# A change to a kernel

A Trainium2 kernel in raw Bass. Each change is traced through the code before it is run; then its result is given, and at the end why.

## The inputs

From the reference program:

~~~python
kernel_name = 'mk_gps_d1_gnn_r8_8e0326'
~~~

The reference program's inputs, by name, type and shape:

~~~text
x: float32 [384, 1024]
src: int32 [6528]
dst: int32 [6528]
edge_type_5: int32 [6528]
L0_gnn_edge_type_weights: float32 [4]
L0_gnn_wq: float32 [1024, 1024]
L0_gnn_bq: float32 [1024]
L0_gnn_wk: float32 [1024, 1024]
L0_gnn_bk: float32 [1024]
L0_gnn_wv: float32 [1024, 1024]
L0_gnn_bv: float32 [1024]
L0_gnn_wiq: float32 [1024, 1024]
L0_gnn_biq: float32 [1024]
L0_gnn_wik: float32 [1024, 1024]
L0_gnn_bik: float32 [1024]
L0_gnn_wiv: float32 [1024, 1024]
L0_gnn_biv: float32 [1024]
L0_gnn_wo: float32 [1024, 1024]
L0_gnn_bo: float32 [1024]
L0_mix_Wqkv: float32 [1024, 3072]
L0_mix_W1: float32 [64, 64]
L0_mix_b1: float32 [64]
L0_mix_W2: float32 [64, 1]
L0_mix_b2: float32 [1]
L0_mix_Wout: float32 [1024, 1024]
L0_mix_bout: float32 [1024]
L0_ffn_q_node_w: float32 [15, 1024]
L0_ffn_q_node_b: float32 [15]
L0_ffn_q_w1: float32 [16, 1024, 64]
L0_ffn_q_b1: float32 [16, 64]
L0_ffn_q_w2: float32 [16, 64, 1024]
L0_ffn_q_b2: float32 [16, 1024]
L0_ffn_k_node_w: float32 [15, 1024]
L0_ffn_k_node_b: float32 [15]
L0_ffn_k_w1: float32 [16, 1024, 64]
L0_ffn_k_b1: float32 [16, 64]
L0_ffn_k_w2: float32 [16, 64, 1024]
L0_ffn_k_b2: float32 [16, 1024]
L0_ffn_v_node_w: float32 [15, 1024]
L0_ffn_v_node_b: float32 [15]
L0_ffn_v_w1: float32 [16, 1024, 64]
L0_ffn_v_b1: float32 [16, 64]
L0_ffn_v_w2: float32 [16, 64, 1024]
L0_ffn_v_b2: float32 [16, 1024]
~~~

## The kernel

This version passes the check below. Parts that the changes do not touch are left out, as marked.

~~~python
from contextlib import ExitStack
import concourse.bass as bass
from concourse import mybir
F32 = mybir.dt.float32
F32R = mybir.dt.float32r
BF16 = mybir.dt.bfloat16
I32 = mybir.dt.int32
ALU = mybir.AluOpType
ACT = mybir.ActivationFunctionType
AX_X = mybir.AxisListType.X
P = 128
N = 384
D = 1024
NT = N // P
KT = D // P
MB = 256
GROUPS = D // MB
DH = 64
HG = MB // DH
E = 6528
ET = E // P
LEAVES = 16
EPS = 1e-5
BIG = 1e30
ATT_SCALE = DH ** -0.5
FFN_SCALE = D ** -0.5
C_BQKV, C_BIQ, C_BIK, C_BIV, C_B1, C_MB1, C_MB2, C_ETW, C_NB = 0, 24, 32, 40, 48, 72, 73, 74, 78
C_ZERO = C_NB + 48
PP = C_ZERO + 2
U_GNN = 6 * GROUPS
U_OUT = U_GNN + 3 * GROUPS
U_FFN = U_OUT + 2 * GROUPS
UNITS = U_FFN + 6 * GROUPS
U_SORT = U_FFN + GROUPS
U_DEEP = U_FFN + 2
U_STAGE = [U_SORT + GROUPS * s for s in range(5)]
U_FIRST, U_SECOND = [U_STAGE[0], U_STAGE[3]], [U_STAGE[1], U_STAGE[2], U_STAGE[4]]
BRANCH = (1, 0, 2)
U_K0, U_A0, U_Q0 = 0, 1, 2
def mix_v(g):
    return 3 + 6 * g
def chain_unit(u):
    return U_A0 if u == 0 else mix_v((u - 1) // 3) + (1, 2, 4)[(u - 1) % 3] if u < 10 else mix_v(3) + u - 9
ON_POOL = (U_A0, mix_v(0), mix_v(0) + 1, U_GNN + 4, U_GNN + 5, U_GNN + 7, U_GNN + 8, U_GNN + 10, U_GNN + 11, U_OUT + 1)
def w_slot(n):
    return n % 4 if n >= U_SORT else n % 2
def raw_slot(n):
    return n % 2 if n < U_DEEP else (n - U_DEEP) % 4
def raw_turn(n):
    return sum(raw_slot(u) == raw_slot(n) for u in range(n)) + 1
def lo_turn(n):
    return sum((u in ON_POOL) == (n in ON_POOL) for u in range(n))
LN_FILLS = 2 * NT
WO_END = (1, 4, 7, 8)
PRE = LN_FILLS
class Index:
    def __init__(self, base, it=None, step=0):
        self.base, self.it, self.step = base, it, step
    def __add__(self, k):
        return Index(self.base + k, self.it, self.step)
    def value(self, times=1, plus=0):
        fixed = self.base * times + plus
        return fixed if self.it is None else self.it * (self.step * times) + fixed
    def slot(self, k):
        assert self.step % k == 0
        return self.base % k
    def turn(self, k):
        assert self.step % k == 0
        return Index(self.base // k, self.it, self.step // k)
class Steps:
    def __init__(self, eng, sem):
        self.eng, self.sem, self.n, self.it, self.per = eng, sem, 0, None, 0
    def begin(self, it, per):
        self.base, self.it, self.per = self.n, it, per
    def end(self, turns):
        assert self.n - self.base == self.per, (self.n - self.base, self.per)
        self.n, self.it = self.base + self.per * turns, None
    def done(self, ins):
        self.n += 1
        ins.then_inc(self.sem, 1)
        self.eng.wait_ge(self.sem, self.n if self.it is None else self.it * self.per + self.n)
def fill_of(n):
    late = n.base >= U_FFN
    return Index(2 * n.base + PRE + (LN_FILLS - 2 * GROUPS if late else 0), n.it, 2 * n.step)
OUT_FILL0 = fill_of(Index(U_SORT)).value()
PAIRS = NT + GROUPS - 1
MOVING = PAIRS - 2
ROWS = PAIRS * P
LAST = ((0, 0), (1, 0), (0, 1), (1, 1), (2, 0), (2, 1))
FILL_AT = U_K0 + 8
T_MIX0 = 0
def t_mix(g, k):
    return Index(T_MIX0 + 14 * g.base + k, g.it, 14 * g.step)
T_GNN0 = 14 * GROUPS
def t_gnn(g, h, t):
    return Index(T_GNN0 + 14 * g.base + 3 * h + t + h // 2)
def t_inv(g, pair):
    return Index(T_GNN0 + 14 * g.base + 7 * pair + 6)
T_FFN0 = T_GNN0 + 14 * GROUPS
def hi_turn(f):
    r = f - T_GNN0
    return f if r < 0 else f - 2 * (r // 14) - (r % 14 > 6)
PV_MIX0 = 0
def pv_hid(g, m):
    return Index(PV_MIX0 + 6 * g.base + m)
def pv_mix(g, h):
    return Index(PV_MIX0 + 2 + 6 * g.base + h)
PV_GNN0 = PV_MIX0 + 6 * GROUPS
def pv_gnn(g, h):
    return Index(PV_GNN0 + 4 * g.base + h, g.it, 4 * g.step)
PV_NODE = PV_GNN0 + 4 * GROUPS
PV_SEL = PV_NODE + 2
def s_of(kind, g, h, t):
    return Index((0 if kind == "mix" else 12 * GROUPS) + 12 * g.base + 3 * h + t, g.it, 12 * g.step)
S_FFN0 = 24 * GROUPS
def o_turn(o):
    b = o.base
    return b - PV_GNN0 + 4 * GROUPS + 1 if b >= PV_GNN0 else 4 * (b // 6) + b % 6 - 1
KEY_TILES = (ET + 3) // 4
KEY_SPLIT = KEY_TILES // 2
PR = 6
TTR_START = 3.0e38
def program(nc, x, wstream, ecols, erows, pp_in, table, w1m, w2m, bo, bout, nodes, leaf_b, krow, xn, x1d, hs, yk, yq, out):
    with ExitStack() as ctx:
        def sb(name, shape, dt):
            return ctx.enter_context(nc.sbuf_tensor(name, shape, dt))
        def region(name, kib, *layouts):
            made = []
            for layout in layouts:
                with ExitStack() as s:
                    made.append([s.enter_context(nc.sbuf_tensor(n, sh, dt)) for n, sh, dt in layout])
            sb(name, [P, int(kib * 256)], F32)
            return made
        def sem(name):
            return ctx.enter_context(nc.semaphore(name))
        ident = sb("ident", [P, P], F32)
        pp = sb("pp", [P, PP], F32)
        raw = sb("raw", [P, 2, KT * MB], F32)
        act3 = [P, KT, N]
        T_X, T_Q, T_K, T_V = 0, KT, 2 * KT, 3 * KT
        slots01, pad, tile8 = 2 * KT * MB, 1024, KT * N
        to_x, to_q, to_k, to_v = (slots01 + pad + i * tile8 for i in range(4))
        (w4_hi,), (_, act_hi), (_, w1_raw, w1_hi, w1_lo, row_e), (_, mask01), (_, mask0, diag, erow_i, erow), (_, key_a), \
            (_, oTm_hi, oTg_hi, y_acc, node_raw, node_both, neg_leaf, nsel, dec, lev1, lev2, lev3, sel,
             counts, before, rowf, starts, groupf, pidx, chosen, places, digits, sums, gapped, gapf, khigh, kmid, ones_b, tri_b), \
            (_, hq_win, iota, idxf, meta, selT_q, selW2), (_, h_tmp), (_, raw2, xg2), (vf_hi, _, pTf_hi, _, kf_hi, qf_hi, hT_hi, hT_lo), (_, pf_ring) = region(
                "region_hi", 68,
                [("w4_hi", [P, 4 * KT, MB], F32R)],
                [("hi_to_x", [P, to_x], F32), ("act_hi", [P, 4 * KT, N], F32R)],
                [("hi_to_pad", [P, slots01], F32), ("w1_raw", [P, 3 * DH], F32), ("w1_hi", [P, 3 * DH], F32R),
                 ("w1_lo", [P, 3 * DH], F32R), ("row_e", [HG, N], F32)],
                [("hi_to_pad2", [P, slots01], F32), ("mask01", [P, 2, N], F32)],
                [("hi_to_v", [P, to_v], F32), ("mask0", [P, NT, N], F32), ("diag", [P, 2, P], F32),
                 ("erow_i", [P, 2, ET], I32), ("erow", [P, 2, ET], F32)],
                [("hi_to_k3", [P, to_k], F32), ("key_a", [P, 4 * KEY_SPLIT * P], F32)],
                [("hi_to_x2", [P, to_x], F32), ("oTm_hi", act3, F32R), ("oTg_hi", act3, F32R), ("y_acc", [P, NT, D], F32),
                 ("node_raw", [P, KT, 48], F32), ("node_both", [P, KT, 96], F32R),
                 ("neg_leaf", [P, D], BF16), ("nsel", [P, N], BF16),
                 ("dec", [P, NT, 3, LEAVES], F32), ("lev1", [P, NT * 3, 2], F32), ("lev2", [P, NT * 3, 4], F32),
                 ("lev3", [P, NT * 3, 8], F32), ("sel", [P, NT * 3, LEAVES], F32),
                 ("counts", [P, NT * 3, 2, GROUPS], BF16), ("before", [P, NT * 3, GROUPS], F32),
                 ("rowf", [P, NT * 3], F32), ("starts", [P, 3, GROUPS], F32), ("groupf", [P, 3 * PAIRS, GROUPS], F32),
                 ("pidx", [P, PAIRS], F32), ("chosen", [P, 2, 3, PAIRS], F32), ("places", [P, 3, MOVING], F32),
                 ("digits", [P, 2, 3, MOVING], F32), ("sums", [P, 2], F32),
                 ("gapped", [P, NT, GROUPS], F32), ("gapf", [P, NT], F32), ("khigh", [P, NT], F32), ("kmid", [P, NT], F32),
                 ("ones_b", [P, P], BF16), ("tri_b", [P, P], BF16)],
# ... lines 167 to 174 left out
        (w4_lo,), (_, act_lo), (_, hid, w2bd, eidx, ew), (_, mask2, rinv), \
            (_, key_b), (_, ecol_i, ecol, ekey, edup, etmp, tri, junk), (_, oTm_lo, oTg_lo, bo_b, bout_b), (_, hc, oh, selx), (_, win2_hi, win2_lo), (_, raw3, b_raw1), (_, win2v_lo), \
            (vf_lo, _, pTf_lo, _, kf_lo, qf_lo, xg01, selT_k, selT_v, selW) = region(
                "region_lo", 68,
                [("w4_lo", [P, 4 * KT, MB], F32R)],
                [("lo_to_x", [P, to_x], F32), ("act_lo", [P, 4 * KT, N], F32R)],
                [("lo_to_pad", [P, slots01], F32), ("hid", [P, 2, N], F32), ("w2bd", [P, 2, HG], F32),
                 ("eidx", [P, ET], I32), ("ew", [P, ET], F32)],
                [("lo_to_pad2", [P, slots01], F32), ("mask2", [P, N], F32), ("rinv", [P, NT, 2, DH], F32)],
                [("lo_to_k3", [P, to_k], F32), ("key_b", [P, E - 4 * KEY_SPLIT * P], F32)],
                [("lo_to_v_half", [P, to_v + tile8 // 2], F32), ("ecol_i", [P, 3, ET], I32), ("ecol", [P, 3, ET], F32),
                 ("ekey", [P, ET], F32), ("edup", [P, ET], F32), ("etmp", [P, ET], F32), ("tri", [P, P], F32), ("junk", [P, 4, P], BF16)],
                [("lo_to_x2", [P, to_x], F32), ("oTm_lo", act3, F32R), ("oTg_lo", act3, F32R), ("bo_b", [P, D], F32),
                 ("bout_b", [P, D], F32)],
                [("lo_to_q", [P, to_q], F32), ("hc", [P, 2, N], F32), ("oh", [P, 3, NT, N], BF16), ("selx", [P, NT * 3, P], BF16)],
                [("lo_to_w2", [P, to_q + 2 * N], F32), ("win2_hi", [P, KT, P], F32R), ("win2_lo", [P, KT, P], F32R)],
                [("lo_to_k2", [P, to_k], F32), ("raw3", [P, KT * MB], F32), ("b_raw1", [P, D], F32)],
                [("lo_to_k4", [P, to_k + KT * MB], F32), ("win2v_lo", [P, KT, P], F32R)],
                [("vf_lo", [P, NT, D], F32R), ("rest_of_slots01_lo", [P, slots01 + pad - NT * D], F32), ("pTf_lo", [P, NT, N], F32R),
                 ("rest_of_x_lo", [P, (KT - NT) * N], F32), ("kf_lo", act3, F32R), ("qf_lo", act3, F32R),
                 ("xg01", [P, 2, D], F32), ("selT_k", [P, NT, P], F32R), ("selT_v", [P, NT, P], F32R), ("selW", [P, 2, P], F32R)])
        xg = [xg01[:, 0, :], xg01[:, 1, :], xg2[:, :]]
        raws = [raw[:, 0, :], raw[:, 1, :], raw2[:, :], raw3[:, :]]
        w4_hi_half, w4_lo_half = (a[:, :, :].rearrange("p a b -> p (a b)").rearrange("p (q m) -> p q m", m=512)
                                  for a in (w4_hi, w4_lo))
        w_hi, w_lo = ([a[:, s * KT:(s + 1) * KT, :] for s in range(4)] for a in (w4_hi, w4_lo))
        mask8 = [mask01[:, 0, :], mask01[:, 1, :], mask2[:, :]]
        (q_st, q_lo, k_st, v_st), (x1, b2_st, b1_st, b_raw0), (xrows, _, win2v_hi) = region(
                "region_heads", 24,
                [("q_st", [P, 2, 2, N], F32R), ("q_lo", [P, 2, 2, N], F32R), ("k_st", [P, 2, 2, N], F32R),
                 ("v_st", [P, NT, HG, 2, DH], F32R)],
                [("x1", [P, NT, D], F32), ("b2_st", [P, D], F32R), ("b1_st", [P, D], F32R), ("b_raw0", [P, D], F32)],
                [("xrows", act3, F32), ("heads_to_raw", [P, 2 * D], F32), ("win2v_hi", [P, KT, P], F32R)])
        b1_by_group = b1_st[:, :].rearrange("p (g m) -> p g m", m=MB)
        node_hi, node_lo = node_both[:, :, 0:48], node_both[:, :, 48:96]
        bias_at = [(b_raw0, b1_st, 0), (b_raw1, b2_st, 0), (b_raw0, b2_st, 64), (b_raw1, b1_st, 64), (b_raw0, b2_st, 64)]
        selT = [selT_k, selT_q, selT_v]
        v_hi, v_lo = v_st[:, :, :, 0, :], v_st[:, :, :, 1, :]
        (nat,), (o_acc,), (y_ring,), (out_sb,) = region(
            "region_nat", 12, [("nat", [P, NT, D], F32)], [("o_acc", act3, F32)],
            [("y_ring", [P, NT, D], F32)],
            [("out_sb", [P, NT, D], F32)])
        (x_sb,), (p_ring, pT_hi, pT_lo), (xT_hi, xT_lo, h_nat) = region(
            "region_x", 18, [("x_sb", [P, NT, D], F32)],
            [("p_ring", [P, PR, N], F32), ("pT_hi", [P, NT, N], F32R), ("pT_lo", [P, NT, N], F32R)],
            [("xT_hi", [P, 2, KT, P], F32R), ("xT_lo", [P, 2, KT, P], F32R), ("h_nat", [P, 2, MB], F32)])
        win_hi, win_lo = ([[a[:, 0, :, :], a[:, 1, :, :], b[:, :, :]] for b in two]
                          for a, two in ((xT_hi, (win2_hi, win2v_hi)), (xT_lo, (win2_lo, win2v_lo))))
        win_sel = [[selW[:, 0, :], selW[:, 1, :], b] for b in (selW2[:, :], selT_k[:, 0, :])]
        y_rows = [[y_ring[:, t, :] for t in range(NT)], xg]
        route = sb("route", [P, 5 * NT + 2], I32)
        idx_k, idx_v, at_k, gap_q, rank_q = (route[:, NT * i:NT * i + NT] for i in range(5))
        packed = route[:, 5 * NT:5 * NT + 2]
        small = sb("small", [P, 160], F32)
        nbias, esum, rsum = small[:, 0:PR], small[:, PR:2 * PR], small[:, 2 * PR:3 * PR]
        alpha, nalpha = small[:, 18:30], small[:, 30:42]
        rowneg, rowsum, rowinv, halfb2 = (small[:, c:c + 1] for c in range(42, 46))
        w8, wtmp, wtmp2 = small[:, 48:52], small[:, 52:56], small[:, 56:60]
        mv = small[:, 60:66].rearrange("p (t c) -> p t c", c=2)
        ve, nmr, rstd, ntmp = (small[:, 66 + 3 * i:69 + 3 * i] for i in range(4))
        steps = small[:, 18:25]
        stats = small[:, 80:152].rearrange("p (t c) -> p t c", t=NT)
        def bank(name):
            return ctx.enter_context(nc.psum_tensor(name, [P, 512], F32))
        with ExitStack() as alias:
            y_bank = alias.enter_context(nc.psum_tensor("y_bank", [P, 2 * NT, 512], F32))
        s_bank = [bank(f"s_bank{i}") for i in range(3)]
        t_bank = [bank(f"t_bank{i}") for i in range(2)]
        g_bank = [bank(f"g_bank{i}") for i in range(2)]
        o_bank = bank("o_bank")
        tri_bank = s_bank[2][:, 0:P]
        h_bank = [[g_bank[f], g_bank[1 - f], s_bank[2]] for f in range(2)]
        wo_bank = [s_bank, [t_bank[0], t_bank[1], o_bank]]
        ln_bank = [[g_bank, s_bank[1:3], t_bank], [g_bank, s_bank[1:3], g_bank]]
        x_in, small_in = [sem(f"x_in{t}") for t in range(NT)], sem("small_in")
        resid_in = sem("resid_in")
        w1_in, node_in = sem("w1_in"), sem("node_in")
        table_set, table_in, edge_out = sem("table_set"), sem("table_in"), sem("edge_out")
        raw_in = [sem(f"raw_in{s}") for s in range(4)]
        consts_ready = sem("consts_ready")
        w_hi_ready, w_lo_ready, w_lo_pool = sem("w_hi_ready"), sem("w_lo_ready"), sem("w_lo_pool")
        o_half = sem("o_half")
        g_full = sem("g_full")
        g_hi = sem("g_hi")
        g_free = sem("g_free")
        s_full = sem("s_full")
        e_in = sem("e_in")
        e_done = sem("e_done")
        p_ready = sem("p_ready")
        t_full, t_hi = sem("t_full"), sem("t_hi")
        t_free = sem("t_free")
        o_full = sem("o_full")
        o_free = sem("o_free")
        key_ready, key_free = sem("key_ready"), sem("key_free")
        erow_in, erow_ready, krow_out = sem("erow_in"), sem("erow_ready"), sem("krow_out")
        key_in = [sem(f"key_in{s}") for s in range(2)]
        soft_a, soft_v = sem("soft_a"), sem("soft_v")
        ln_v, ln_a = sem("ln_v"), sem("ln_a")
        wo_full, ln_root = sem("wo_full"), sem("ln_root")
        half_ready = sem("half_ready")
        row_v, row_a_sem = sem("row_v"), sem("row_a_sem")
        w1_ready = sem("w1_ready")
        split_done = sem("split_done")
        inv_ready = sem("inv_ready")
        node_ready, node_hi_ready, sel_ready = sem("node_ready"), sem("node_hi_ready"), sem("sel_ready")
        sel_taken = sem("sel_taken")
        leaf_ready = sem("leaf_ready")
        bias_zeroed, nsel_ready = sem("bias_zeroed"), sem("nsel_ready")
        b_in, b_hi, b_lo = ([sem(f"{n}{k}") for k in range(5)] for n in ("b_in", "b_hi", "b_lo"))
        b1_masked = {k: sem(f"b1_masked{k}") for k in (0, 3)}
        route_set, sort_set, counts_ready, counted = sem("route_set"), sem("sort_set"), sem("counts_ready"), sem("counted")
        selx_ready, oh_ready, meta_ready = sem("selx_ready"), sem("oh_ready"), sem("meta_ready")
        inv_full, idx_ready, rows_ready = sem("inv_full"), sem("idx_ready"), sem("rows_ready")
        rows_filled, xn_out, x1_out, x1_in = sem("rows_filled"), sem("xn_out"), sem("x1_out"), sem("x1_in")
        xg_in = [sem(f"xg_in{t}") for t in range(NT)]
        x_full, x_a, x_v = sem("x_full"), sem("x_a"), sem("x_v")
        xT_hi_ready, xT_ready, sw_ready = sem("xT_hi_ready"), sem("xT_ready"), sem("sw_ready")
        st_full, st_done = sem("st_full"), sem("st_done")
        hn_out, hw_in = sem("hn_out"), [sem(f"hw_in{part}") for part in range(2)]
        hn_full, hn_ready = sem("hn_full"), sem("hn_ready")
        h_full, h_ready = sem("h_full"), sem("h_ready")
        hT_full, hT_hi_ready, hT_ready = sem("hT_full"), sem("hT_hi_ready"), sem("hT_ready")
        y_full, y_act, y_dve = sem("y_full"), sem("y_act"), sem("y_dve")
        yq_out, back_in = sem("yq_out"), [sem(f"back_in{t}") for t in range(NT)]
        bt_full, bt_hi, bt_ready = sem("bt_full"), sem("bt_hi"), sem("bt_ready")
        yk_out, k_in = sem("yk_out"), [sem(f"k_in{t}") for t in range(NT)]
        vf_hi_ready, vf_ready = sem("vf_hi_ready"), sem("vf_ready")
        out_ready, out_done = sem("out_ready"), sem("out_done")
        dve_step, act_step, pool_step = sem("dve_step"), sem("act_step"), sem("pool_step")
        block = ctx.enter_context(nc.Block())
        def flat(a):
            return a.rearrange("p a b -> p (a b)")
        def load_packed(engine, which):
            return nc.values_load(packed[0:1, which:which + 1], engines=(engine,), min_val=0, max_val=4 ** (3 * MOVING) - 1,
                                  skip_runtime_bounds_check_because="twelve digits of two bits")
        def digit(value, f, p, most):
            return nc.s_assert_within((value >> (2 * (MOVING * f + p - 1))) & 3, 0, most,
                                      skip_runtime_bounds_check_because="the sort clamps each digit")
        def tile_at(tiles, f, p):
            if p in (0, PAIRS - 1):
                return slice(0, P) if p == 0 else slice((NT - 1) * P, N)
            return bass.ds(digit(tiles, f + 1, p, NT - 1) * P, P)
        def next_bias(col, s, it):
            return Index(col + 2, it, 4) if s == 0 else Index(col + 4, it, C_ZERO - (col + 4))
        @block.sync
        def _(sp):
            for t in range(NT):
                sp.dma_start(x_sb[:, t, :], x[t * P:(t + 1) * P, :]).then_inc(x_in[t], 16)
            for s in range(2):
                sp.dma_start(raw[:, s, :], wstream[s]).then_inc(raw_in[s], 16)
            sp.wait_ge(erow_ready, 1)
            sp.dma_start(krow.rearrange("(p e) -> p e", p=P), erow[:, 0, :]).then_inc(krow_out, 16)
            sp.wait_ge(krow_out, 16)
# ... lines 328 to 330 left out
            for n in range(2, UNITS):
                if n == FILL_AT:
# ... lines 333 to 335 left out
                elif n >= U_DEEP + 4:
                    sp.wait_ge(w_lo_pool if n - 4 in ON_POOL else w_lo_ready, lo_turn(n - 4) + 1)
                elif n - 2 in ON_POOL:
                    sp.wait_ge(w_lo_pool, lo_turn(n - 2) + 1)
                else:
                    sp.wait_ge(w_lo_ready, lo_turn(n - 2) + 1)
                sp.dma_start(raws[raw_slot(n)], wstream[n]).then_inc(raw_in[raw_slot(n)], 16)
            sp.wait_ge(x1_out, 16 * NT)
            sp.wait_ge(h_full, 2 * PAIRS)
            for t in range(NT):
                sp.dma_start(x1[:, t, :], x1d[t * P:(t + 1) * P, :]).then_inc(x1_in, 16)
            for i, (t, half) in enumerate(LAST):
                cols = slice(half * 512, half * 512 + 512)
                sp.wait_ge(out_ready, i + 1)
                sp.dma_start(out[t * P:(t + 1) * P, cols], out_sb[:, t, cols]).then_inc(out_done, 16)
            sp.wait_ge(out_done, 16 * 2 * NT)
        @block.gpsimd
        def _(pool):
            own = Steps(pool, pool_step)
            def split_lo(n):
                pool.wait_ge(w_hi_ready, n + 1)
                to = w_slot(n)
                nc.gpsimd.tensor_tensor(flat(w_lo[to][:, :, :]), raws[raw_slot(n)], flat(w_hi[to][:, :, :]),
                                        ALU.subtract).then_inc(w_lo_pool, 1)
            own.done(nc.gpsimd.memset(ident[:, :], 0.0))
            nc.gpsimd.affine_select(out=ident[:, :], in_=ident[:, :], compare_op=ALU.not_equal, fill=1.0, base=0,
                                    pattern=[[-1, P]], channel_multiplier=1).then_inc(consts_ready, 1)
            nc.gpsimd.memset(w1_raw[:, :], 0.0)
            own.done(nc.gpsimd.memset(w2bd[:, :, :], 0.0))
            for a in range(2):
                r = slice(a * DH, (a + 1) * DH)
                pool.dma_start(w1_raw[r, DH:2 * DH], w1m).then_inc(w1_in, 16)
                for m in range(2):
                    pool.dma_start(w2bd[r, m, 2 * m + a:2 * m + a + 1], w2m).then_inc(w1_in, 16)
            nc.gpsimd.memset(q_lo[:, :, :, :].bitcast(F32), 0.0).then_inc(consts_ready, 1)
            own.done(nc.gpsimd.memset(tri[:, :], 1.0))
            nc.gpsimd.affine_select(out=tri[:, :], in_=tri[:, :], compare_op=ALU.is_gt, fill=0.0, base=0,
                                    pattern=[[1, P]], channel_multiplier=-1).then_inc(consts_ready, 1)
            own.done(nc.gpsimd.memset(mask0[:, :, :], -BIG))
            pool.wait_ge(erow_in, 16)
            own.done(nc.gpsimd.tensor_copy(erow[:, :, :], erow_i[:, :, :]))
            own.done(nc.gpsimd.tensor_scalar(erow[:, 0, :], erow[:, 0, :], float(N), None, ALU.mult))
            nc.gpsimd.tensor_tensor(erow[:, 0, :], erow[:, 0, :], erow[:, 1, :], ALU.add).then_inc(erow_ready, 1)
            pool.wait_ge(raw_in[0], 16)
            pool.wait_ge(ln_v, 2 * NT)
            nc.gpsimd.tensor_copy(flat(w_hi[0][:, :, :]), raw[:, 0, :]).then_inc(w_hi_ready, 1)
            split_lo(U_A0)
            pool.wait_ge(soft_v, 3)
            own.done(nc.gpsimd.tensor_scalar(diag[:, 0, :], ident[:, :], -1.0, BIG, ALU.add, ALU.mult))
            own.done(nc.gpsimd.tensor_scalar(diag[:, 1, :], ident[:, :], w8[:, 3:4], None, ALU.mult))
            for t in range(NT):
                last = nc.gpsimd.tensor_tensor(mask0[:, t, t * P:(t + 1) * P], diag[:, 0, :], diag[:, 1, :],
                                               ALU.add)
            own.done(last)
            pool.dma_start(table.rearrange("(t p m) a -> p t (m a)", t=NT, p=P), mask0[:, :, :]) \
                .then_inc(table_set, 16)
            code = ecol[:, 2, :]
            own.done(nc.gpsimd.tensor_scalar(etmp[:, :], code, 1.0, 4.0, ALU.is_lt, ALU.mult))
            own.done(nc.gpsimd.tensor_tensor(etmp[:, :], etmp[:, :], code, ALU.add))
            own.done(nc.gpsimd.tensor_scalar(etmp[:, :], etmp[:, :], -1.0, 0.0, ALU.add, ALU.max))
            own.done(nc.gpsimd.tensor_scalar(etmp[:, :], etmp[:, :], 3.0, None, ALU.min))
            own.done(nc.gpsimd.tensor_scalar(ew[:, :], etmp[:, :], 0.0, w8[:, 0:1], ALU.is_equal, ALU.mult))
            for k in range(1, 4):
                own.done(nc.gpsimd.tensor_scalar(code, etmp[:, :], float(k), w8[:, k:k + 1], ALU.is_equal, ALU.mult))
                own.done(nc.gpsimd.tensor_tensor(ew[:, :], ew[:, :], code, ALU.add))
            pool.wait_ge(row_v, 2)
            split_lo(mix_v(0))
            split_lo(mix_v(0) + 1)
            pool.wait_ge(key_free, KEY_TILES)
            own.done(nc.gpsimd.tensor_scalar(edup[:, :], edup[:, :], 0.0, float(2 * N * N), ALU.is_gt, ALU.mult))
            own.done(nc.gpsimd.tensor_tensor(ekey[:, :], ekey[:, :], edup[:, :], ALU.add))
            own.done(nc.gpsimd.tensor_copy(eidx[:, :], ekey[:, :]))
            pool.wait_ge(table_set, 16)
            for e in range(ET):
                nc.gpsimd.indirect_dma_start(table, bass.IndirectOffsetOnAxis(ap=eidx[:, e:e + 1], axis=0),
                                             ew[:, e:e + 1], None, bounds_check=N * N - 1, oob_is_err=False) \
                  .then_inc(edge_out, 16)
                pool.wait_ge(edge_out, 16 * (e + 1))
            pool.wait_ge(g_full, fill_of(Index(mix_v(3) + 1)).value())
            for t in range(NT):
                pool.dma_start(mask8[t], table[t * P * N:(t + 1) * P * N, :].rearrange("(p m) a -> p (m a)", p=P)) \
                    .then_inc(table_in, 16)
            def split_mix(c):
                both = slice(2 * c, 2 * c + 2)
                own.done(nc.gpsimd.tensor_copy(oTm_hi[:, both, :], o_acc[:, both, :]))
                nc.gpsimd.tensor_tensor(oTm_lo[:, both, :], o_acc[:, both, :], oTm_hi[:, both, :],
                                        ALU.subtract).then_inc(split_done, 1)
            def split_gnn(gi):
                pool.wait_ge(t_free, t_inv(Index(gi), 1).value(1, 3))
                both = slice(2 * gi, 2 * gi + 2)
                for k in range(2 * gi, 2 * gi + 2):
                    last = nc.gpsimd.tensor_scalar(o_acc[:, k, :], o_acc[:, k, :], pp[:, C_BIV + k:C_BIV + k + 1],
                                                   None, ALU.add)
                own.done(last)
                own.done(nc.gpsimd.tensor_copy(oTg_hi[:, both, :], o_acc[:, both, :]))
                if gi == GROUPS - 1:
                    pool.wait_ge(w_lo_ready, lo_turn(U_OUT + 4) + 1)
                nc.gpsimd.tensor_tensor(oTg_lo[:, both, :], o_acc[:, both, :], oTg_hi[:, both, :], ALU.subtract) \
                  .then_inc(split_done, 1)
            pool.wait_ge(o_free, 1 + PV_GNN0)
            pool.wait_ge(g_full, fill_of(Index(U_GNN)).value())
            split_mix(0)
            split_mix(1)
            split_lo(U_GNN + 4)
            split_mix(2)
            split_mix(3)
            for n in (U_GNN + 5, U_GNN + 7, U_GNN + 8, U_GNN + 10, U_GNN + 11):
                split_lo(n)
            pool.wait_ge(g_full, fill_of(Index(U_GNN + 11)).value())
            for t in range(NT):
                pool.dma_start(y_acc[:, t, :], x[t * P:(t + 1) * P, :]).then_inc(resid_in, 16)
            pool.dma_start(bo_b[:, :], bo.partition_broadcast(P)).then_inc(resid_in, 16)
            pool.dma_start(bout_b[:, :], bout.partition_broadcast(P)).then_inc(resid_in, 16)
            split_gnn(0)
            split_lo(U_OUT + 1)
            split_gnn(1)
            pool.wait_ge(w_lo_ready, lo_turn(U_OUT + 2) + 1)
            split_gnn(2)
            pool.wait_ge(g_full, fill_of(Index(U_OUT)).value())
            pool.dma_start(node_raw[:, :, :], nodes).then_inc(node_in, 16)
            pool.wait_ge(o_free, pv_gnn(Index(GROUPS - 1), HG - 1).value(1, 2))
            def bias_rows(k):
                raw_b, _, base = bias_at[k]
                pool.dma_start(raw_b[base:base + LEAVES, :], leaf_b[k]).then_inc(b_in[k], 16)
            for k in (0, 3, 1, 2):
                bias_rows(k)
            split_gnn(3)
            pool.wait_ge(s_full, S_FFN0)
            for a in (b2_st[:, :], b1_st[:, :]):
                nc.gpsimd.memset(a.bitcast(F32), 0.0).then_inc(bias_zeroed, 1)
            pool.wait_ge(e_done, 3 + S_FFN0)
            own.done(nc.gpsimd.memset(neg_leaf[:, :], -BIG))
            own.done(nc.gpsimd.affine_select(out=neg_leaf[:, :], in_=neg_leaf[:, :], compare_op=ALU.is_ge, fill=0.0,
                                             base=0, pattern=[[1, D]], channel_multiplier=-DH))
            nc.gpsimd.affine_select(out=neg_leaf[:, :], in_=neg_leaf[:, :], compare_op=ALU.is_ge, fill=0.0,
                                    base=DH - 1, pattern=[[-1, D]], channel_multiplier=DH).then_inc(leaf_ready, 1)
            nc.gpsimd.memset(nsel[:, :], 0.0).then_inc(leaf_ready, 1)
            for i in range(PAIRS + 1):
                nc.gpsimd.memset(steps[:, i:i + 1], float(i * P)).then_inc(route_set, 1)
            for f in range(3):
                for i in range(MOVING):
                    nc.gpsimd.memset(places[:, f, i:i + 1], float(4 ** (MOVING * f + i))).then_inc(route_set, 1)
            nc.gpsimd.memset(ones_b[:, :], 1.0).then_inc(route_set, 1)
            own.done(nc.gpsimd.memset(tri_b[:, :], 1.0))
            nc.gpsimd.affine_select(out=tri_b[:, :], in_=tri_b[:, :], compare_op=ALU.is_gt, fill=0.0, base=0,
                                    pattern=[[1, P]], channel_multiplier=-1).then_inc(route_set, 1)
            def mask_b1(k):
                raw_b, _, base = bias_at[k]
                at = raw_b[base:base + LEAVES, :]
                pool.wait_ge(b_in[k], 16)
                own.done(nc.gpsimd.affine_select(out=at, in_=at, compare_op=ALU.is_ge, fill=-BIG,
                                                 base=0, pattern=[[1, D]], channel_multiplier=-DH))
                nc.gpsimd.affine_select(out=at, in_=at, compare_op=ALU.is_ge, fill=-BIG,
                                        base=DH - 1, pattern=[[-1, D]], channel_multiplier=DH).then_inc(b1_masked[k], 1)
# ... lines 490 to 546 left out
        def _(act):
# ... lines 548 to 681 left out
            take_K(Index(U_K0), 0, None)
            act.wait_ge(soft_v, 2)
            nc.scalar.activation(wtmp, wtmp, ACT.Ln).then_inc(soft_a, 1)
            take_K(Index(U_K0), 1, None)
# ... lines 686 to 713 left out
            for gi in range(GROUPS):
# ... lines 715 to 727 left out
                for h in range(HG):
# ... lines 729 to 739 left out
                    if (gi, h) == (2, 1):
                        act.wait_ge(table_set, 16)
# ... lines 742 to 753 left out
            for gi in range(GROUPS + 1):
                g, last = Index(gi), Index(gi - 1)
                n = Index(U_GNN + 3 * gi + 2)
# ... lines 757 to 975 left out
        def _(dve):
# ... lines 977 to 980 left out
            def split_lo(n):
                to = w_slot(n.base)
                dve.wait_ge(w_hi_ready, n.value(1, 1))
                V.tensor_tensor(flat(w_lo[to][:, :, :]), raws[raw_slot(n.base)], flat(w_hi[to][:, :, :]), ALU.subtract) \
                 .then_inc(w_lo_ready, 1)
# ... lines 986 to 1099 left out
            def key_tile(c):
# ... lines 1101 to 1104 left out
                for j in range(min(4, ET - 4 * c)):
# ... lines 1106 to 1138 left out
                V.scalar_tensor_tensor(wtmp, etw, -1.0, etw, ALU.mult, ALU.max).then_inc(soft_v, 1)
            for t in range(NT):
                dve.wait_ge(x_in[t], 16)
                norm(x_sb, 0, t, (0, 1), small_parts if t == 2 else None)
            take_norm(0, 0)
            own.done(V.tensor_copy(flat(ecol[:, :, :]), flat(ecol_i[:, :, :])))
            take_norm(0, 1)
            V.scalar_tensor_tensor(ekey[:, :], ecol[:, 0, :], float(N), ecol[:, 1, :], ALU.mult, ALU.add) \
             .then_inc(key_ready, 1)
            take_norm(0, 2)
            split_lo(Index(U_K0))
            dve.wait_ge(consts_ready, 3)
            dve.wait_ge(key_ready, 1)
            own.done(V.tensor_copy(tri_bank, tri[:, :]))
            key_tile(0)
            take_K(Index(U_K0), 0, None)
            key_tile(1)
            dve.wait_ge(soft_a, 1)
            V.tensor_scalar(wtmp, wtmp, 1.0, None, ALU.add).then_inc(soft_v, 1)
            dve.wait_ge(w1_ready, 1)
            V.tensor_tensor(w1_lo[:, :], w1_raw[:, :], w1_hi[:, :], ALU.subtract).then_inc(w1_ready, 1)
            dve.wait_ge(soft_a, 2)
            own.done(V.tensor_scalar(wtmp2, etw, 0.0, None, ALU.max))
            own.done(V.tensor_tensor(wtmp2, wtmp2, wtmp, ALU.add))
            V.tensor_scalar(w8, wtmp2, 1.0 / ATT_SCALE, None, ALU.mult).then_inc(soft_v, 1)
            take_K(Index(U_K0), 1, None)
            key_tile(2)
            split_lo(Index(U_Q0))
            key_tile(3)
            key_tile(4)
            take_chain(0, 0)
            key_tile(5)
            row_max(Index(0))
            take_chain(0, 1)
            key_tile(6)
            row_third(Index(0))
            key_tile(7)
            take_Q(Index(U_Q0), 0, None)
            key_tile(8)
            take_alpha(Index(0))
            key_tile(9)
            take_Q(Index(U_Q0), 1, None)
            for c in range(10, KEY_TILES):
                key_tile(c)
            for gi in range(GROUPS):
                g = Index(gi)
                n = Index(mix_v(gi))
                more = gi < GROUPS - 1
                u = 1 + 3 * gi
                if gi == 0:
                    maxima("mix", g, 0)
                    take_V(n, 0)
                    normals("mix", g, 0, (0, 1))
                    take_V(n, 1)
                    normals("mix", g, 0, (2,))
                else:
                    maxima("mix", g, 0)
                    split_lo(n + 1)
                    normals("mix", g, 0)
                    take_V(n, 0)
                    take_V(n, 1)
                for h in range(HG):
                    def take(m):
                        if more and h == 2:
                            take_K(n + 3, m, None)
                        elif more:
                            take_chain(u + (0, 1, None, 2)[h], m)
                        elif h < 2:
                            take_chain(u + h, m)
                        elif h == 2:
                            take_K(n + 3, m, C_BIK)
                        elif m == 0:
                            take_Q(n + 4, m, C_BIQ)
                    def tile(t):
                        return t_mix(g, 2 + 3 * h + t)
                    if (gi, h) == (3, 0):
                        dve.wait_ge(edge_out, 16)
                    take_pT(tile, (0, 1))
                    if h < HG - 1:
                        maxima("mix", g, h + 1, (0, 1))
                    take_pT(tile, (2,))
                    if h < HG - 1:
                        maxima("mix", g, h + 1, (2,))
                        normals("mix", g, h + 1, (0,))
                    split_lo(n + (2 + h))
                    take(0)
                    if h < HG - 1:
                        normals("mix", g, h + 1, (1, 2))
                    join(g, h, pv_mix(g, h))
                    take(1)
                if more:
                    row_max(g + 1)
                    split_lo(n + 6)
                    row_third(g + 1)
                    take_Q(n + 5, 0, None)
                    take_alpha(g + 1)
                    take_Q(n + 5, 1, None)
            dve.wait_ge(table_in, 16 * NT)
            for gi in range(GROUPS + 1):
                g, last = Index(gi), Index(gi - 1)
                n = Index(U_GNN + 3 * gi + 2)
                more = gi < GROUPS - 1
                def tile(h):
                    return lambda t: t_gnn(g, h, t)
                def last_tile(t):
                    return t_gnn(last, HG - 1, t)
                if gi < GROUPS:
                    maxima("gnn", g, 0)
                if gi:
                    take_pT(last_tile, (0, 1))
                    if gi < GROUPS:
                        take_K(n + -1, 1, C_BIK + 2 * gi)
                    take_pT(last_tile, (2,))
                    split_lo(n + 1)
                    join(last, HG - 1, pv_gnn(last, HG - 1))
                    scale_pair(last, 1)
                else:
                    split_lo(n + 1)
                    take_Q(n + -1, 1, C_BIQ)
                if gi == GROUPS:
                    break
                take_V(n, 0)
                take_pT(tile(0), (0, 1))
                maxima("gnn", g, 1, (0, 1))
                take_pT(tile(0), (2,))
                take_V(n, 1)
                maxima("gnn", g, 1, (2,))
                inverse(g, 0)
                join(g, 0, pv_gnn(g, 0))
                take_pT(tile(1), (0, 1))
                maxima("gnn", g, 2, (0, 1))
                if not more:
                    dve.wait_ge(resid_in, 16 * (NT + 2))
                    add_out(n + 1, 0)
                take_pT(tile(1), (2,))
                if more:
                    take_Q(n + 1, 0, C_BIQ + 2 * (gi + 1))
                maxima("gnn", g, 2, (2,))
                join(g, 1, pv_gnn(g, 1))
                scale_pair(g, 0)
                maxima("gnn", g, 3)
                if more:
                    take_Q(n + 1, 1, C_BIQ + 2 * (gi + 1))
                else:
                    add_out(n + 1, 1)
                if not more:
                    split_lo(n + 3)
                take_pT(tile(2))
                if more:
                    take_K(n + 2, 0, C_BIK + 2 * (gi + 1))
                else:
                    add_out(n + 2, 0)
                join(g, 2, pv_gnn(g, 2))
                inverse(g, 1)
                if not more:
                    add_out(n + 2, 1)
            def add_wo(c, t):
                dve.wait_ge(wo_full, ((2, 3, 4), (5, 6, 8))[c][t])
                cols = slice(c * 512, (c + 1) * 512)
                own.done(V.tensor_tensor(x1[:, t, cols], y_acc[:, t, cols], wo_bank[c][t][:, :], ALU.add))
            own.done(V.tensor_tensor(bo_b[:, :], bo_b[:, :], bout_b[:, :], ALU.add))
            add_out(Index(U_OUT + 2), 0)
            split_lo(Index(U_OUT + 4))
            add_out(Index(U_OUT + 2), 1)
            add_out(Index(U_OUT + 3), 0)
            split_lo(Index(U_OUT + 5))
            add_out(Index(U_OUT + 3), 1)
            dve.wait_ge(g_free, fill_of(Index(U_OUT + 4)).value(1, 2))
            for t in range(NT):
                add_bias(t)
            dve.wait_ge(node_hi_ready, 1)
            V.tensor_tensor(node_lo, node_raw[:, :, :], node_hi, ALU.subtract) \
             .then_inc(node_ready, 1)
            split_lo(Index(U_OUT + 6))
            def half_row(c, t):
                add_wo(c, t)
                V.bn_stats(stats[:, t, 6 * c:6 * c + 6], x1[:, t, c * 512:(c + 1) * 512])
            half_row(0, 0)
            half_row(0, 1)
            split_lo(Index(U_OUT + 7))
            half_row(0, 2)
            late = fill_of(Index(U_FFN)).value() - LN_FILLS
            add_wo(1, 0)
            norm(x1, 1, 0, (1,))
            add_wo(1, 1)
            norm(x1, 1, 1, (1,))
            take_norm(late, 0)
            add_wo(1, 2)
            norm(x1, 1, 2, (1,))
            take_norm(late, 1)
            split_lo(Index(U_FFN))
            take_norm(late, 2)
            split_lo(Index(U_FFN + 1))
            dve.wait_ge(o_full, PV_NODE + 2)
# ... lines 1333 to 1485 left out
            split_lo(Index(U_FFN + 2))
# ... lines 1487 to 1490 left out
            split_lo(Index(U_FFN + 3))
# ... lines 1492 to 1501 left out
            split_lo(Index(U_SORT))
# ... lines 1503 to 1509 left out
            split_lo(Index(U_SORT + 1))
            split_lo(Index(U_SORT + 2))
            for f in range(2):
                i0, n0 = PAIRS * f, U_FIRST[f]
                for p in range(PAIRS):
# ... lines 1515 to 1522 left out
                    if p + f == 1:
                        split_lo(Index(n0 + 3))
                    if p in (NT, PAIRS - 1):
                        split_lo(Index(n0 + GROUPS + p // 4))
                for b in ((0, 1), (2,))[f]:
                    u0 = U_SECOND[b]
                    for p in range(PAIRS):
# ... lines 1530 to 1533 left out
                        if b != 1 and p < 2:
                            split_lo(Index(u0 + 2 + p))
                        elif p == 0:
                            split_lo(Index(u0 + 3))
                        if (b, p) == (1, PAIRS - 1):
                            take_y(1, NT - 1)
                        if b < 2 and p >= NT:
                            split_lo(Index(u0 + GROUPS + p - NT))
# ... lines 1542 to 1582 left out
        def _(pe):
# ... lines 1584 to 1734 left out
            def in_A(m, k):
                if (m, k) == (0, 4):
                    pe.wait_ge(w1_ready, 2)
                    taken(fill_of(Index(U_K0)))
                    hidden_layer(first, 0)
                if (m, k) == (1, 1):
                    taken(fill_of(Index(U_K0)) + 1)
# ... lines 1742 to 1750 left out
            gemm_T(Index(U_K0), act_hi, act_lo, T_X, hi_first=True)
# ... lines 1752 to 1815 left out
            for gi in range(GROUPS):
                g, last = Index(gi), Index(gi - 1)
                n = Index(U_GNN + 3 * gi + 2)
# ... lines 1819 to 2253 left out
def kernel(**inputs):
# ... lines 2255 to 2282 left out
    stream = [mix[n] for n in range(U_GNN)]
# ... lines 2284 to 2303 left out
    ecols = np.stack([arr(n).reshape(ET, P).T for n in ("src", "dst", "edge_type_5")], axis=1)
# ... lines 2305 to 2310 left out
    arrays = {
# ... lines 2312 to 2314 left out
        "erows": np.stack([arr(n).reshape(P, ET) for n in ("src", "dst")], axis=1),
# ... lines 2316 to 2337 left out
~~~

## The check

Each version is built for the chip and then run in the instruction-level simulator with its race detector on. The run must end, and the outputs must be finite and agree with the reference within bounds. A version can fail by a data race, a semaphore race, a deadlock, NaN or inf, wrong values, a read of memory that it has not written, or a refusal by the build. The simulator fills memory that was never written with NaN and refuses most reads of bytes that still belong to an earlier tile.

## Change 1, to the kernel above

~~~diff
--- before.py
+++ after.py
@@ -249,7 +249,8 @@
         x_in, small_in = [sem(f"x_in{t}") for t in range(NT)], sem("small_in")
         resid_in = sem("resid_in")
         w1_in, node_in = sem("w1_in"), sem("node_in")
-        table_set, table_in, edge_out = sem("table_set"), sem("table_in"), sem("edge_out")
+        table_set, table_in = sem("table_set"), sem("table_in")
+        edge_out = [sem(f"edge_out{i}") for i in range(2)]
         raw_in = [sem(f"raw_in{s}") for s in range(4)]
         consts_ready = sem("consts_ready")
         w_hi_ready, w_lo_ready, w_lo_pool = sem("w_hi_ready"), sem("w_lo_ready"), sem("w_lo_pool")
@@ -409,8 +410,10 @@
             for e in range(ET):
                 nc.gpsimd.indirect_dma_start(table, bass.IndirectOffsetOnAxis(ap=eidx[:, e:e + 1], axis=0),
                                              ew[:, e:e + 1], None, bounds_check=N * N - 1, oob_is_err=False) \
-                  .then_inc(edge_out, 16)
-                pool.wait_ge(edge_out, 16 * (e + 1))
+                  .then_inc(edge_out[e % 2], 16)
+                if e:
+                    pool.wait_ge(edge_out[(e - 1) % 2], 16 * ((e - 1) // 2 + 1))
+            pool.wait_ge(edge_out[(ET - 1) % 2], 16 * ((ET - 1) // 2 + 1))
             pool.wait_ge(g_full, fill_of(Index(mix_v(3) + 1)).value())
             for t in range(NT):
                 pool.dma_start(mask8[t], table[t * P * N:(t + 1) * P * N, :].rearrange("(p m) a -> p (m a)", p=P)) \
@@ -1212,7 +1215,7 @@
                     def tile(t):
                         return t_mix(g, 2 + 3 * h + t)
                     if (gi, h) == (3, 0):
-                        dve.wait_ge(edge_out, 16)
+                        dve.wait_ge(edge_out[0], 16)
                     take_pT(tile, (0, 1))
                     if h < HG - 1:
                         maxima("mix", g, h + 1, (0, 1))
~~~

### Trace

1. Hunks in order.
 - Hunk 1: `edge_out` becomes a list of two semaphores, `edge_out0` and `edge_out1`; `table_set` and `table_in` keep their names.
 - Hunk 2: scatter `e` increments `edge_out[e % 2]`. The wait after it now covers scatter `e - 1`, with a closing wait after the loop. It touches DRAM `table`, `eidx` and `ew`.
 - Hunk 3: the dve wait at `(gi, h) == (3, 0)` moves to `edge_out[0]`, value 16.

2. Does the extra semaphore fit? The printed `sem(...)` calls come to about 130 before the change, and one is added. The Trainium skill's overview gives 256 per NeuronCore, of which some are reserved, so it likely fits. The name becomes a Python list; its printed uses are all indexed. The left-out lines cannot be checked for another use.

3. Loop counts, with E = 6528 and ET = 51.
 - e=0: scatter 0 adds 16 to sem0, no wait.
 - e=1: scatter 1 adds to sem1, then sem0 >= 16.
 - e=2: scatter 2 adds to sem0, then sem1 >= 16*(1//2+1) = 16.
 - e=3: scatter 3 adds to sem1, then sem0 >= 16*(2//2+1) = 32.
 - e=25: adds to sem1, then waits for 24 on sem0 >= 16*13 = 208; scatters 0,2,...,24 are 13.
 - e=50: adds to sem0, then waits for 49 on sem1 >= 16*25 = 400; the odd scatters 1..49 are 25.
 - After the loop: sem0 >= 16*(25+1) = 416; the even scatters 0..50 are 26.
 Every value is reachable, so no hang comes from these counts.

4. Can one wait be met by mixed increments? Scatter 2 is issued only after sem0 >= 16, so scatter 0 has finished. Scatter 3 is issued only after sem1 >= 16. Each semaphore therefore has at most one scatter in flight, and each threshold is a full total. The two-DMAs-on-one-semaphore hazard does not arise.

5. Does the dve wait still mean the same? Before, 16 on the single semaphore meant scatter 0 had landed, because scatter 1 was issued after it. Now sem0 = 16 can come only from scatter 0, as scatter 2 is behind it. The meaning is unchanged: the Pool's work on `edup`, `ekey` and `eidx` is done. Later scatters read `eidx` and `ew`, which the old wait did not cover either.

6. Is the table read after every scatter? The `mask8[t]` loads follow the closing wait on scatter 50 and, in the loop, the wait on scatter 49. Earlier scatters were waited for in turn. That edge is intact.

7. Is the initial fill ordered before the scatters? `pool.wait_ge(table_set, 16)` stands in front of the loop, unchanged.

8. What orders scatter 1 against scatter 0? The code issues 0 with no wait, then issues 1. Both write `table`, through `IndirectOffsetOnAxis` over axis 0. Afterwards 1 and 2 overlap, since the wait between them covers only 0; likewise 49 and 50. The Trainium skill's DMA page says issue on one queue or engine orders neither completion nor writes, and names the completion semaphore as the available order. So no printed line orders neighbouring scatters.

9. Do they touch the same bytes? `edup` greater than 0 adds `2 * N * N` to the key, beyond `N * N - 1`, so `bounds_check` drops those entries with `oob_is_err=False`. If the key tiles mark all but one edge of each equal pair, surviving words are distinct across all 51 scatters. The body of `key_tile` is left out. By actual addresses the overlap may then be harmless, and values would be right in either order.

10. Does distinctness hold at the access level? The destination handed to each scatter is the whole `table`, its rows chosen only by data in `eidx`. A check working on the access pattern sees two unordered writes to the same DRAM tensor. Each element is also 4 bytes, and the DMA page says transfers under 512 B are done as read-modify-write, so neighbouring words in two flights are not plainly independent. The removed per-scatter wait was the only line ordering those writes.

11. Weighing. Semaphore values, the dve wait, the fill and the readback all close. The open place is the pair of scatters in flight on `table`, starting with e=0 and e=1; nothing orders them, and only run-time data could keep them apart. The forecast is a data race reported on `table`. The remaining chance of a pass rests on the detector resolving actual rows and on the left-out deduplication being complete.

Verdict before the run: it fails with a data race (chance of passing: 35 in 100).

### Result

The version failed with a data race.

~~~text
RaceCondition: Single-core race (core 0)
WRITE(edge_table) without proper synchronization with prior op WRITE(edge_table) that updates edge_out1 to 48, but this WRITE only waited on edge_out1 >= 32. Both are SDMA packets (numbered per (queue, engine) ring, over the whole run, in the order their producers registered them): prior is packet #12 on SWDGE queue 0 (qPoolDynamic) engine 15; current is packet #13 on SWDGE queue 0 (qPoolDynamic) engine 0: different SDMA engines of one queue, and nothing but a waited semaphore orders packets across engines. Remedy: wait the earlier DMA's semaphore before issuing the later one, or keep every pa [cut]
Prior Instruction I-312 :  PL DMACopy out=[dt.float32@edge_table_set:[[1, 147456], [1, 1]]] in=[dt.float32@ew_set+5:[[51, 128], [1, 1]], dt.int32@eidx_set+5:[[51, 128], [1, 1]], R[Pool_val_147455_310]] queue=qPoolDynamic mode=Copy oob_is_err=False cce_op=AluOpType.bypass single_packet=False ant_dge_precooked=False  update:S[edge_out1]+=16
Current Instruction I-316 :  PL DMACopy out=[dt.float32@edge_table_set:[[1, 147456], [1, 1]]] in=[dt.float32@ew_set+6:[[51, 128], [1, 1]], dt.int32@eidx_set+6:[[51, 128], [1, 1]], R[Pool_val_147455_314]] queue=qPoolDynamic mode=Copy oob_is_err=False cce_op=AluOpType.bypass single_packet=False ant_dge_precooked=False  update:S[edge_out0]+=16
~~~

## Why change 1 failed

Another version passed the same check. Against the failing version (the hunks that bear on the fault; 5 others are left out):

~~~diff
--- before.py
+++ after.py
@@ -249,8 +249,7 @@
         x_in, small_in = [sem(f"x_in{t}") for t in range(NT)], sem("small_in")
         resid_in = sem("resid_in")
         w1_in, node_in = sem("w1_in"), sem("node_in")
-        table_set, table_in = sem("table_set"), sem("table_in")
-        edge_out = [sem(f"edge_out{i}") for i in range(2)]
+        table_set, table_in, edge_out = sem("table_set"), sem("table_in"), sem("edge_out")
         raw_in = [sem(f"raw_in{s}") for s in range(4)]
         consts_ready = sem("consts_ready")
         w_hi_ready, w_lo_ready, w_lo_pool = sem("w_hi_ready"), sem("w_lo_ready"), sem("w_lo_pool")
@@ -410,10 +409,8 @@
             for e in range(ET):
                 nc.gpsimd.indirect_dma_start(table, bass.IndirectOffsetOnAxis(ap=eidx[:, e:e + 1], axis=0),
                                              ew[:, e:e + 1], None, bounds_check=N * N - 1, oob_is_err=False) \
-                  .then_inc(edge_out[e % 2], 16)
-                if e:
-                    pool.wait_ge(edge_out[(e - 1) % 2], 16 * ((e - 1) // 2 + 1))
-            pool.wait_ge(edge_out[(ET - 1) % 2], 16 * ((ET - 1) // 2 + 1))
+                  .then_inc(edge_out, 16)
+                pool.wait_ge(edge_out, 16 * (e + 1))
             pool.wait_ge(g_full, fill_of(Index(mix_v(3) + 1)).value())
             for t in range(NT):
                 pool.dma_start(mask8[t], table[t * P * N:(t + 1) * P * N, :].rearrange("(p m) a -> p (m a)", p=P)) \
~~~

Scatter `e` increments `edge_out[e % 2]`, but the wait after it, `edge_out[(e - 1) % 2], 16 * ((e - 1) // 2 + 1)`, covers only the scatter before.

The prior instruction reads `ew_set+5`, so it is e=5. On `edge_out1`, scatters 1, 3 and 5 bring 16, 32 and 48. After issuing 5, the Pool waits for e=4: `edge_out0` >= 48. It then issues 6. The last wait on `edge_out1` was the one for e=3, >= 32. Thus write 6 to `table` is not ordered after write 5, which is what the message prints.

The deciding rule is in the message and on the Trainium skill's DMA page: sharing a queue does not order one DMA's write after another's, and in the message's words nothing but a waited semaphore orders packets across the SDMA engines of one queue.

The repair returns to one `edge_out` and `pool.wait_ge(edge_out, 16 * (e + 1))` after each scatter. That wait cures the missing order; it does not merely hide it.

Harm on a chip is unclear. The `edup` and `bounds_check` lines aim to leave distinct addresses within one scatter, but the body of `key_tile` is left out. The DMA page says a DMA below 512 B does read-modify-write, so even neighbouring words may be exposed. Not run.

The trace in hindsight. Step 8 decided it: one scatter is issued while its predecessor is unwaited, on the same `table`. The counts in step 3 hold (416 and 400 at the end), and so does the semaphore total of about 130 in step 2.

The message names e=5 and e=6, while step 11 starts at e=0 and e=1. Those are unordered too; why the report starts later is not shown.

Step 9 rested on the left-out `key_tile` body. The result does not settle whether the checker compares actual rows, the doubt of step 10, nor whether data would be lost on a chip.

To carry over. When a wait after each indirect scatter into one DRAM tensor is moved one scatter back, check which completion has been waited for at each issue: correct semaphore totals and the shared queue do not order neighbouring writes.
